# A change to a kernel

A Trainium2 kernel in raw Bass. Each change is traced through the code before it is run; then its result is given, and at the end why.

## The reference

~~~python
import numpy as np
import jax
import jax.numpy as jnp
def _softmax(x, axis=-1):
    return jax.nn.softmax(x, axis=axis)
def _gelu(x):
    return jax.nn.gelu(x, approximate=True)
def _silu(x):
    return jax.nn.silu(x)
def _sigmoid(x):
    return jax.nn.sigmoid(x)
def _layernorm(x, axis=-1, eps=1e-05):
    m = jnp.mean(x, axis=axis, keepdims=True)
    v = jnp.var(x, axis=axis, keepdims=True)
    return (x - m) / jnp.sqrt(v + eps)
def _scatter_add(tgt, idx, src, axis=0):
    return tgt.at[idx].add(src)
def _segment_sum(src, seg, n):
    return jax.ops.segment_sum(src, seg, n)
kernel_name = 'mk_cond_resid_d1_seqx_r2_f87d8e'
def setup_inputs(seed: int=0):
    np.random.seed(seed)
    _w = jnp.asarray
    def _rec_inputs():
        import jax
        import jax.numpy as jnp
        _rk = jax.random.key(seed)
        x = -7.109e-05 + 0.9999 * jax.random.normal(jax.random.fold_in(_rk, 1), (128, 128, 1024), jnp.float32)
        _lenS = 128 - jax.random.randint(jax.random.fold_in(_rk, 7), (128,), 0, max(1, 128 // 4) + 1, jnp.int32)
        _lenS2 = 128 - jax.random.randint(jax.random.fold_in(_rk, 8), (128,), 0, max(1, 128 // 4) + 1, jnp.int32)
        itok_B_0_7 = jax.random.randint(jax.random.fold_in(_rk, 11), (128,), 0, 8, jnp.int32)
        return (x, itok_B_0_7)
    x, itok_B_0_7 = _rec_inputs()
    def _L0_cond_setup():
        import jax, jax.numpy as jnp
        import numpy as np
        B, C, D, T, N_SUBJECTS = (128, 128, 128, 1024, 8)
        key = jax.random.key(seed)
        kx, ks, kw = jax.random.split(key, 3)
        x = jax.random.normal(kx, (B, C, T), dtype=jnp.float32)
        subjects = jax.random.randint(ks, (B,), 0, N_SUBJECTS, dtype=jnp.int64)
        weights = jax.random.normal(kw, (N_SUBJECTS, C, D), dtype=jnp.float32) * (1.0 / C ** 0.5)
        return {'x': x, 'subjects': subjects, 'weights': weights}
    _L0_cond_all = _L0_cond_setup()
    _L0_cond_in = {k: v for k, v in _L0_cond_all.items() if k in ('weights',)}
    del _L0_cond_all
    return {'x': x, 'itok_B_0_7': itok_B_0_7, 'L0_cond_weights': _L0_cond_in['weights']}
def reference(x, itok_B_0_7, L0_cond_weights):
    import jax
    import jax.numpy as jnp
    def _L0_cond_ref(x, subjects, weights):
        import jax, jax.numpy as jnp
        import numpy as np
        B, C, D, T, N_SUBJECTS = (128, 128, 128, 1024, 8)
        w = weights[subjects]
        out = jnp.einsum('bct,bcd->bdt', x, w)
        return out
    x = x + _L0_cond_ref(x, itok_B_0_7, L0_cond_weights)
    return x
_drawn_inputs = setup_inputs
def setup_inputs(seed=0):
    import zlib
    import numpy as np
    out = dict(_drawn_inputs(seed))
    spreads = {}
    factors = {}
    for name, (base, spread) in spreads.items():
        noise = np.random.default_rng([zlib.crc32(name.encode()), seed]).standard_normal(out[name].shape)
        drawn = base * np.exp(spread * noise) if base else spread * noise
        out[name] = jnp.asarray(drawn.astype(out[name].dtype))
    for name, factor in factors.items():
        out[name] = (out[name] * factor).astype(out[name].dtype)
    return out
~~~

## The kernel

This version passes the check below.

~~~python
import numpy as np
import concourse.bass as bass
from concourse import mybir
from contextlib import ExitStack
PSUM_BANK_COLS = 512
DMA_INC = 16
SLOTS = 8
PAIR = 2
PICK_AHEAD = 4
PRODUCTS = 2
LAST = 4
def subject_residual_kernel(nc, x, subjects, weights, out):
    f32, i32 = mybir.dt.float32, mybir.dt.int32
    B, C, T = x.shape
    S, _, D = weights.shape
    assert C == D == nc.NUM_PARTITIONS
    H, R = C // 2, 2
    TILES = B // 2
    LAPS, REST = divmod(TILES, SLOTS)
    assert REST == 0 and SLOTS % PRODUCTS == 0 and SLOTS >= 2 * PICK_AHEAD and PICK_AHEAD > PRODUCTS
    PAIRS, PAIR_SLOTS = TILES // PAIR, SLOTS // PAIR
    assert SLOTS % PAIR == 0 and LAST % PAIR == 0
    BANKS = T // PSUM_BANK_COLS
    SINGLE = (*range(PAIR), *range(TILES - LAST, TILES))
    SUBJECT_ROWS = 16
    def stores(pairs, place):
        return sum(PAIR if (pair * PAIR_SLOTS + place) * PAIR in SINGLE else 1 for pair in range(pairs))
    LOW, HIGH = slice(0, H), slice(H, C)
    EVEN, ODD = slice(0, H), slice(H, D)
    EVENS, ODDS = slice(0, S, 2), slice(1, S, 2)
    add = mybir.AluOpType.add
    x_of_pair = x.rearrange("(n j a) (h r) t -> n (a h) j (r t)", j=PAIR, a=2, r=R)
    out_of_pair = out.rearrange("(n j a) (h r) t -> n (a h) j (r t)", j=PAIR, a=2, r=R)
    with ExitStack() as ctx:
        x_ring = ctx.enter_context(nc.sbuf_tensor("x_ring", [C, SLOTS, R, T], f32))
        weight_halves = ctx.enter_context(nc.sbuf_tensor("weight_halves", [C, S // 2, R, D], f32))
        weight_bank = ctx.enter_context(nc.sbuf_tensor("weight_bank", [C, S, R, D], f32))
        weight_ring = ctx.enter_context(nc.sbuf_tensor("weight_ring", [C, SLOTS, R, D], f32))
        eye = ctx.enter_context(nc.sbuf_tensor("eye", [C, H], f32))
        subject_row = ctx.enter_context(nc.sbuf_tensor("subject_row", [SUBJECT_ROWS, B], i32))
        product = [[ctx.enter_context(nc.psum_tensor(f"product{i}_{a}", [D, T], f32)) for a in range(2)]
                   for i in range(PRODUCTS)]
        subjects_in = ctx.enter_context(nc.semaphore("subjects_in"))
        clamped = ctx.enter_context(nc.semaphore("clamped"))
        weights_in = ctx.enter_context(nc.semaphore("weights_in"))
        eye_zero = ctx.enter_context(nc.semaphore("eye_zero"))
        eye_low = ctx.enter_context(nc.semaphore("eye_low"))
        eye_high = ctx.enter_context(nc.semaphore("eye_high"))
        bank_low = ctx.enter_context(nc.semaphore("bank_low"))
        eyes_added = ctx.enter_context(nc.semaphore("eyes_added"))
        bank_high = ctx.enter_context(nc.semaphore("bank_high"))
        x_in = [ctx.enter_context(nc.semaphore(f"x_in{s}")) for s in range(PAIR_SLOTS)]
        x_out = [ctx.enter_context(nc.semaphore(f"x_out{s}")) for s in range(PAIR_SLOTS)]
        picked = ctx.enter_context(nc.semaphore("picked"))
        multiplied = ctx.enter_context(nc.semaphore("multiplied"))
        summed = ctx.enter_context(nc.semaphore("summed"))
        copied = ctx.enter_context(nc.semaphore("copied"))
        block = ctx.enter_context(nc.Block())
        @block.sync
        def _(sp):
            sp.dma_start(weight_halves[:, :, :, :],
                         weights.rearrange("(i a) (h r) d -> (a h) i (r d)", a=2, r=R)).then_inc(weights_in, DMA_INC)
            for pair in range(PAIRS):
                lap, place = divmod(pair, PAIR_SLOTS)
                if lap:
                    sp.wait_ge(x_out[place], stores(lap, place) * DMA_INC)
                sp.dma_start(x_ring[:, place * PAIR:(place + 1) * PAIR, :, :], x_of_pair[pair]).then_inc(x_in[place], DMA_INC)
        @block.gpsimd
        def _(pool):
            pool.memset(eye[:, :], 0.0).then_inc(eye_zero, 1)
            pool.wait_ge(eye_zero, 1)
            for begin, made in ((0, eye_low), (H, eye_high)):
                half = slice(begin, begin + H)
                pool.affine_select(eye[half, :], eye[half, :], pattern=[[-1, H]], base=0, channel_multiplier=1,
                                   compare_op=mybir.AluOpType.not_equal, fill=1.0).then_inc(made, 1)
        @block.vector
        def _(dve):
            def bank(half, source, subjects_of):
                return dve.tensor_copy(
                    weight_bank[half, subjects_of, :, :].rearrange("h i r (q k) -> h i r q k", q=2),
                    weight_halves[source, :, :, :].rearrange("h i r (k q) -> h i r q k", q=2))
            def add_eye(half, row, columns):
                cells = weight_bank[half, :, row, columns]
                return dve.tensor_tensor(cells, cells, eye[half, :].rearrange("h (s k) -> h s k", s=1).broadcast_to(
                    (H, S, H)), add)
            def subjects_of(tile):
                _, numbers = nc.values_load_multi_w_load_instructions(
                    subject_row[0:1, tile * 2:(tile + PICK_AHEAD) * 2], engines=(mybir.EngineType.DVE,), min_val=0,
                    max_val=S - 1, skip_runtime_bounds_check_because="DVE has clamped subject_row to 0 .. S - 1")
                return numbers
            def pick(slot, numbers):
                for subject, half in zip(numbers, (LOW, HIGH)):
                    done = dve.tensor_copy(weight_ring[half, slot, :, :], weight_bank[half, bass.ds(subject, 1), :, :])
                return done
            def sums(tile, slot):
                low, high = product[slot % PRODUCTS]
                dve.wait_ge(multiplied, tile + 1)
                dve.tensor_tensor(x_ring[LOW, slot, 0, :], low[LOW, :], x_ring[LOW, slot, 0, :], add)
                dve.tensor_tensor(x_ring[HIGH, slot, 1, :], high[HIGH, :], x_ring[HIGH, slot, 1, :], add).then_inc(summed, 1)
            dve.sem_inc(summed, PRODUCTS)
            dve.wait_ge(subjects_in, DMA_INC)
            dve.tensor_scalar(subject_row[0:1, :], subject_row[0:1, :], 0, S - 1, mybir.AluOpType.max,
                              mybir.AluOpType.min).then_inc(clamped, 1)
            dve.wait_ge(weights_in, DMA_INC)
            bank(LOW, LOW, EVENS)
            bank(LOW, HIGH, ODDS).then_inc(bank_low, 1)
            dve.wait_ge(eye_low, 1)
            dve.wait_ge(bank_low, 1)
            add_eye(LOW, 1, ODD)
            dve.wait_ge(eye_high, 1)
            dve.wait_ge(bank_high, 1)
            add_eye(HIGH, 0, EVEN).then_inc(eyes_added, 1)
            dve.wait_ge(eyes_added, 1)
            dve.wait_ge(clamped, 1)
            numbers = subjects_of(0)
            for tile in range(PICK_AHEAD):
                pick(tile, numbers[tile * 2:tile * 2 + 2]).then_inc(picked, 1)
            for tile in range(TILES):
                sums(tile, tile % SLOTS)
                ahead = tile + PICK_AHEAD
                if ahead < TILES:
                    if ahead % PICK_AHEAD == 0:
                        numbers = subjects_of(ahead)
                    own = ahead % PICK_AHEAD * 2
                    pick(ahead % SLOTS, numbers[own:own + 2])
        @block.scalar
        def _(act):
            def bank(half, source, subjects_of):
                return act.copy(
                    weight_bank[half, subjects_of, :, :].rearrange("h i r (q k) -> h i r q k", q=2),
                    weight_halves[source, :, :, :].rearrange("h i r (k q) -> h i r q k", q=2))
            def cross(tile, slot):
                low, high = product[slot % PRODUCTS]
                act.wait_ge(multiplied, tile + 1)
                act.copy(x_ring[LOW, slot, 1, :], low[HIGH, :])
                act.copy(x_ring[HIGH, slot, 0, :], high[LOW, :]).then_inc(copied, 1)
            def whole(tile):
                act.wait_ge(copied, tile + (PRODUCTS + 1))
                act.wait_ge(summed, tile + (PRODUCTS + 1))
            act.dma_start(subject_row[:, :], subjects.rearrange("(one b) -> one b", one=1).broadcast_to(
                (SUBJECT_ROWS, B))).then_inc(subjects_in, DMA_INC)
            act.sem_inc(copied, PRODUCTS)
            act.wait_ge(weights_in, DMA_INC)
            bank(HIGH, LOW, EVENS)
            bank(HIGH, HIGH, ODDS).then_inc(bank_high, 1)
            for tile in range(TILES):
                slot = tile % SLOTS
                place, j = divmod(slot, PAIR)
                cross(tile, slot)
                if tile in SINGLE:
                    whole(tile)
                    act.dma_start(out_of_pair[tile // PAIR, :, j, :], x_ring[:, slot, :, :]).then_inc(x_out[place], DMA_INC)
                elif j == PAIR - 1:
                    whole(tile)
                    act.dma_start(out_of_pair[tile // PAIR], x_ring[:, place * PAIR:(place + 1) * PAIR, :, :]).then_inc(
                        x_out[place], DMA_INC)
            for place in reversed(range(PAIR_SLOTS)):
                act.wait_ge(x_out[place], DMA_INC * stores(LAPS, place))
        @block.tensor
        def _(pe):
            def multiply(tile, slot, landed):
                pe.wait_ge(summed, tile + 1)
                pe.wait_ge(copied, tile + 1)
                if slot % PAIR == 0:
                    pe.wait_ge(x_in[slot // PAIR], landed)
                for n in range(BANKS):
                    cols = slice(n * PSUM_BANK_COLS, (n + 1) * PSUM_BANK_COLS)
                    for r in range(R):
                        for a, half in enumerate((LOW, HIGH)):
                            last = pe.matmul(product[slot % PRODUCTS][a][:, cols], weight_ring[half, slot, r, :],
                                             x_ring[half, slot, r, cols], start=r == 0, stop=r == R - 1,
                                             tile_position=(a * H, 0))
                last.then_inc(multiplied, 1)
            pe.wait_ge(picked, PRODUCTS)
            with pe.Fori(0, LAPS) as lap:
                for slot in range(SLOTS):
                    multiply(lap * SLOTS + slot, slot, lap * DMA_INC + DMA_INC)
def kernel(x, itok_B_0_7, L0_cond_weights):
    import concourse.bacc as bacc
    from concourse.bass_utils import run_bass_kernel_spmd
    nc = bacc.Bacc("TRN2", target_bir_lowering=False, num_devices=1)
    arrays = {"x": np.ascontiguousarray(x), "subjects": np.ascontiguousarray(itok_B_0_7),
              "weights": np.ascontiguousarray(L0_cond_weights)}
    given = [nc.dram_tensor(name, a.shape, mybir.dt.from_np(a.dtype), kind="ExternalInput").ap()
             for name, a in arrays.items()]
    out = nc.dram_tensor("out", arrays["x"].shape, mybir.dt.float32, kind="ExternalOutput").ap()
    subject_residual_kernel(nc, *given, out)
    return run_bass_kernel_spmd(nc, [arrays], core_ids=[0]).results[0]["out"]
~~~

## The check

Each version is built for the chip and then run in the instruction-level simulator with its race detector on. The run must end, and the outputs must be finite and agree with the reference within bounds. A version can fail by a data race, a semaphore race, a deadlock, NaN or inf, wrong values, a read of memory that it has not written, or a refusal by the build. The simulator fills memory that was never written with NaN and refuses most reads of bytes that still belong to an earlier tile. The race detector takes semaphore waits and drains, with what follows from them, as order. Queue order serves between TensorE's matmuls and transposes, except in the row-tile case below; on another engine it does not order a compute instruction's write after an earlier compute instruction's read, whatever the distance. It also counts as data races, when nothing orders them, two engines on one PSUM bank and 32-partition quadrant, reads included; two matmuls from different row tiles of one tiling mode into one bank and quadrant; and two Pool instructions in which different Q7 cores both read or both write the same 16 partitions, the cores being counted from each operand's start partition. A wait on an engine's compute instruction covers its earlier compute instructions. Most reads of SBUF or PSUM bytes last written under another tensor's name are refused, padding included.

## Change 1, to the kernel above

~~~diff
--- before.py
+++ after.py
@@ -4,11 +4,11 @@
 from contextlib import ExitStack
 PSUM_BANK_COLS = 512
 DMA_INC = 16
-SLOTS = 8
-PAIR = 2
+SLOTS = 16
+PLACE = 4
+LOADS_AHEAD = 3
 PICK_AHEAD = 4
 PRODUCTS = 2
-LAST = 4
 def subject_residual_kernel(nc, x, subjects, weights, out):
     f32, i32 = mybir.dt.float32, mybir.dt.int32
     B, C, T = x.shape
@@ -16,21 +16,22 @@
     assert C == D == nc.NUM_PARTITIONS
     H, R = C // 2, 2
     TILES = B // 2
-    LAPS, REST = divmod(TILES, SLOTS)
-    assert REST == 0 and SLOTS % PRODUCTS == 0 and SLOTS >= 2 * PICK_AHEAD and PICK_AHEAD > PRODUCTS
-    PAIRS, PAIR_SLOTS = TILES // PAIR, SLOTS // PAIR
-    assert SLOTS % PAIR == 0 and LAST % PAIR == 0
+    LAPS = TILES // SLOTS
+    assert TILES % SLOTS == 0 and SLOTS % PLACE == 0 and SLOTS % PRODUCTS == 0 and PICK_AHEAD > PRODUCTS
+    PLACES = SLOTS // PLACE
+    LOADS = ((0, 2), (2, 2), *((tile, PLACE) for tile in range(PLACE, TILES - PLACE, PLACE)), (TILES - 4, 2), (TILES - 2, 2))
+    STORES = ((0, 1), (1, 1), (2, 2), (4, 2), (6, 2), *((tile, PLACE) for tile in range(2 * PLACE, TILES - PLACE, PLACE)),
+              *((tile, 1) for tile in range(TILES - PLACE, TILES)))
     BANKS = T // PSUM_BANK_COLS
-    SINGLE = (*range(PAIR), *range(TILES - LAST, TILES))
     SUBJECT_ROWS = 16
-    def stores(pairs, place):
-        return sum(PAIR if (pair * PAIR_SLOTS + place) * PAIR in SINGLE else 1 for pair in range(pairs))
+    def stores_before(tile, place):
+        return sum(first < tile and first // PLACE % PLACES == place for first, _ in STORES)
     LOW, HIGH = slice(0, H), slice(H, C)
     EVEN, ODD = slice(0, H), slice(H, D)
     EVENS, ODDS = slice(0, S, 2), slice(1, S, 2)
     add = mybir.AluOpType.add
-    x_of_pair = x.rearrange("(n j a) (h r) t -> n (a h) j (r t)", j=PAIR, a=2, r=R)
-    out_of_pair = out.rearrange("(n j a) (h r) t -> n (a h) j (r t)", j=PAIR, a=2, r=R)
+    x_of_tile = x.rearrange("(n a) (h r) t -> (a h) n (r t)", a=2, r=R)
+    out_of_tile = out.rearrange("(n a) (h r) t -> (a h) n (r t)", a=2, r=R)
     with ExitStack() as ctx:
         x_ring = ctx.enter_context(nc.sbuf_tensor("x_ring", [C, SLOTS, R, T], f32))
         weight_halves = ctx.enter_context(nc.sbuf_tensor("weight_halves", [C, S // 2, R, D], f32))
@@ -49,8 +50,10 @@
         bank_low = ctx.enter_context(nc.semaphore("bank_low"))
         eyes_added = ctx.enter_context(nc.semaphore("eyes_added"))
         bank_high = ctx.enter_context(nc.semaphore("bank_high"))
-        x_in = [ctx.enter_context(nc.semaphore(f"x_in{s}")) for s in range(PAIR_SLOTS)]
-        x_out = [ctx.enter_context(nc.semaphore(f"x_out{s}")) for s in range(PAIR_SLOTS)]
+        x_in = [ctx.enter_context(nc.semaphore(f"x_in{s}")) for s in range(PLACES)]
+        x_out = [ctx.enter_context(nc.semaphore(f"x_out{s}")) for s in range(PLACES)]
+        x_second = ctx.enter_context(nc.semaphore("x_second"))
+        x_last = ctx.enter_context(nc.semaphore("x_last"))
         picked = ctx.enter_context(nc.semaphore("picked"))
         multiplied = ctx.enter_context(nc.semaphore("multiplied"))
         summed = ctx.enter_context(nc.semaphore("summed"))
@@ -60,11 +63,18 @@
         def _(sp):
             sp.dma_start(weight_halves[:, :, :, :],
                          weights.rearrange("(i a) (h r) d -> (a h) i (r d)", a=2, r=R)).then_inc(weights_in, DMA_INC)
-            for pair in range(PAIRS):
-                lap, place = divmod(pair, PAIR_SLOTS)
-                if lap:
-                    sp.wait_ge(x_out[place], stores(lap, place) * DMA_INC)
-                sp.dma_start(x_ring[:, place * PAIR:(place + 1) * PAIR, :, :], x_of_pair[pair]).then_inc(x_in[place], DMA_INC)
+            for i, (tile, count) in enumerate(LOADS):
+                slot = tile % SLOTS
+                place = slot // PLACE
+                if tile >= SLOTS:
+                    sp.wait_ge(x_out[place], stores_before(tile, place) * DMA_INC)
+                elif i == LOADS_AHEAD:
+                    sp.wait_ge(x_in[0], DMA_INC)
+                elif i > LOADS_AHEAD:
+                    sp.wait_ge(x_second, DMA_INC)
+                landed = x_second if tile == 2 else x_last if tile == TILES - 2 else x_in[place]
+                sp.dma_start(x_ring[:, slot:slot + count, :, :].rearrange("p s r t -> p s (r t)"),
+                             x_of_tile[:, tile:tile + count, :]).then_inc(landed, DMA_INC)
         @block.gpsimd
         def _(pool):
             pool.memset(eye[:, :], 0.0).then_inc(eye_zero, 1)
@@ -95,6 +105,10 @@
             def sums(tile, slot):
                 low, high = product[slot % PRODUCTS]
                 dve.wait_ge(multiplied, tile + 1)
+                if tile + PRODUCTS == 2:
+                    dve.wait_ge(x_second, DMA_INC)
+                if tile + PRODUCTS == TILES - 2:
+                    dve.wait_ge(x_last, DMA_INC)
                 dve.tensor_tensor(x_ring[LOW, slot, 0, :], low[LOW, :], x_ring[LOW, slot, 0, :], add)
                 dve.tensor_tensor(x_ring[HIGH, slot, 1, :], high[HIGH, :], x_ring[HIGH, slot, 1, :], add).then_inc(summed, 1)
             dve.sem_inc(summed, PRODUCTS)
@@ -143,26 +157,23 @@
             act.wait_ge(weights_in, DMA_INC)
             bank(HIGH, LOW, EVENS)
             bank(HIGH, HIGH, ODDS).then_inc(bank_high, 1)
-            for tile in range(TILES):
-                slot = tile % SLOTS
-                place, j = divmod(slot, PAIR)
-                cross(tile, slot)
-                if tile in SINGLE:
-                    whole(tile)
-                    act.dma_start(out_of_pair[tile // PAIR, :, j, :], x_ring[:, slot, :, :]).then_inc(x_out[place], DMA_INC)
-                elif j == PAIR - 1:
-                    whole(tile)
-                    act.dma_start(out_of_pair[tile // PAIR], x_ring[:, place * PAIR:(place + 1) * PAIR, :, :]).then_inc(
-                        x_out[place], DMA_INC)
-            for place in reversed(range(PAIR_SLOTS)):
-                act.wait_ge(x_out[place], DMA_INC * stores(LAPS, place))
+            for first, count in STORES:
+                for tile in range(first, first + count):
+                    cross(tile, tile % SLOTS)
+                whole(first + count - 1)
+                slot = first % SLOTS
+                act.dma_start(out_of_tile[:, first:first + count, :],
+                              x_ring[:, slot:slot + count, :, :].rearrange("p s r t -> p s (r t)")).then_inc(
+                    x_out[slot // PLACE], DMA_INC)
+            for place in range(PLACES):
+                act.wait_ge(x_out[place], DMA_INC * stores_before(TILES, place))
         @block.tensor
         def _(pe):
             def multiply(tile, slot, landed):
                 pe.wait_ge(summed, tile + 1)
                 pe.wait_ge(copied, tile + 1)
-                if slot % PAIR == 0:
-                    pe.wait_ge(x_in[slot // PAIR], landed)
+                if slot % PLACE == 0:
+                    pe.wait_ge(x_in[slot // PLACE], landed)
                 for n in range(BANKS):
                     cols = slice(n * PSUM_BANK_COLS, (n + 1) * PSUM_BANK_COLS)
                     for r in range(R):
~~~

### Trace

1. Hunks in the diff's order.
   - Constants: SLOTS goes from 8 to 16. PLACE=4 and LOADS_AHEAD=3 are new; PAIR and LAST are removed.
   - Geometry: LAPS, PLACES, the tables LOADS and STORES, `stores_before`, and the DRAM views `x_of_tile` and `out_of_tile`.
   - Semaphores: `x_in` and `x_out` per place of four slots; `x_second` and `x_last` are new.
   - SP: loads follow LOADS, with new waits and a chosen `landed` semaphore.
   - DVE `sums`: waits on `x_second` and `x_last` for two particular tiles.
   - ACT: stores follow STORES; the final waits use `stores_before(TILES, place)`.
   - PE: the `x_in` wait comes at every fourth slot.

2. Space and numbers. B=128, so TILES=64, LAPS=4, PLACES=4. Per partition `x_ring` takes 16·2·1024·4 = 131072 bytes, `weight_ring` 16384, `weight_bank` 8192 and `weight_halves` 4096, with under 1 KiB for the rest. That is about 157 KiB, far below the roughly 208 KiB usable that the Trainium skill gives in "SBUF — State Buffer".

3. Views. In `"(n a) (h r) t -> (a h) n (r t)"`, a steps C·T = 131072 elements and h steps 2048 with count 64. Since 64·2048 = 131072, (a h) merges into one step. (r t) is contiguous, on DRAM and in `x_ring[:, slot:slot + count, :, :].rearrange("p s r t -> p s (r t)")` alike. Shapes match: [128, count, 2048] on both sides. The partitions remain in dim 0.

4. The tables by hand.
   - LOADS: (0,2), (2,2), (4,4), (8,4), ..., (56,4), (60,2), (62,2).
   - STORES: (0,1), (1,1), (2,2), (4,2), (6,2), (8,4), ..., (56,4), (60,1), (61,1), (62,1), (63,1).
   - Both cover tiles 0 to 63 once, and no entry crosses the ring's end: 12+4=16, and tile 60 sits in slot 12.

5. Do the `x_in` counts fit PE? Place 0 receives loads 0, 16, 32, 48 (load 2 goes to `x_second`). Places 1 and 2 receive four each. Place 3 receives 12, 28, 44, 60 (load 62 goes to `x_last`). PE waits `lap * DMA_INC + DMA_INC`, that is 16, 32, 48, 64 at slots 0, 4, 8, 12. The counts agree.

6. Is tile 2 read before load 2 lands? `sums(0)` meets `tile + PRODUCTS == 2` and waits for `x_second`, then raises `summed` from 2 to 3. PE's tile 2 needs `pe.wait_ge(summed, tile + 1)`, which is 3. The read is ordered through DVE. Tile 3 follows on PE.

7. First trips on SP. Indexes 0, 1 and 2 (tiles 0, 2, 4) issue without a wait. Index 3 (tile 8) waits `x_in[0]` at 16, which load 0 alone supplies. Index 4 (tile 12) waits `x_second` at 16, which load 2 supplies. Load 16, the next increment of `x_in[0]`, comes after both in SP's program and after the stores of slots 0 to 3, so it cannot fill that count.

8. Ring reuse, first and middle trips. Load 16, place 0: `stores_before(16, 0)` counts firsts 0, 1, 2, so 48, all three stores of slots 0 to 3. Load 20, place 1: firsts 4 and 6, so 32. Load 24: first 8, so 16. Load 32: firsts 0, 1, 2, 16, so 64. Each full count covers exactly the stores issued before it for that place, so all data has left. The stores do not depend on the load that waits.

9. Last trips. Load 60 has slot 12, place 3: `first < tile and first // PLACE % PLACES == place` accepts 12, 28, 44, giving 3·16 = 48. Those stores precede tile 60, so this load issues.

   Load 62 has slot 14, place 14//4 = 3. Now `first < 62` with place 3 accepts 12, 28, 44 and also 60 and 61, because 60//4 = 15 and 61//4 = 15, and 15 % 4 = 3. The count is 5, so SP executes `sp.wait_ge(x_out[3], 80)`. Slots 14 and 15 were emptied by store 44, at 48; the extra 32 belong to stores of the same lap.

10. Can the stores of 60 and 61 happen before load 62? Store 60 follows `whole(60)`, which is `act.wait_ge(summed, tile + (PRODUCTS + 1))`, so `summed` ≥ 63. `summed` begins at 2 and gains one per `sums`, so 63 arrives only when `sums(60)` ends. `sums(60)` meets `tile + PRODUCTS == TILES - 2` (62 = 62) and first runs `dve.wait_ge(x_last, DMA_INC)`. Only `landed = ... x_last if tile == TILES - 2` raises `x_last`, and that is load 62.

    The circle is: SP's load 62 waits for store 60; ACT's store 60 waits for `sums(60)`; DVE's `sums(60)` waits for `x_last`; `x_last` waits for load 62. `x_out[3]` stops at 48 against 80.

11. Does anything else supply those counts? `x_out[3]` is raised only by ACT's stores in slots 12 to 15, and the remaining stores, 61 to 63, are behind store 60 in ACT's program. No other instruction increments `x_last`. The cycle therefore does not depend on timing.

12. Remaining places. `copied` and `summed` keep their old meaning, and product banks still alternate by `slot % PRODUCTS`, with 16 even. `pick` into `ahead % SLOTS` overwrites the weights of tile ahead−16, already multiplied before `sums(tile)` was passed. Grouped stores of four call `whole` on the last tile, whose `summed` and `copied` counts cover the earlier three. No race or illegal operand appears on the way to tile 60.

13. Weighing. The operands are legal, the space fits, and tiles 0 to 59 are ordered. The wait for 80 on `x_out[3]` before load 62 closes a cycle on every schedule, so the run is forecast to stop near the end, with SP, DVE, ACT and then PE blocked.

Verdict before the run: it deadlocks (chance of passing: 3 in 100).

### Result

The version deadlocked.

~~~text
DeadlockException: Deadlock detected!
simulate(): machine quiescent with 13 timeline(s) still parked — deadlock:
  Core 0: ACT waits for DVE, DVE waits for SP, SP waits for ACT.
  The program has branches, so an instruction said to be still to come may never run.
  Core 0: ACT is stuck at I-1848 (DMACopy, kernel.py:165): summed (Sem121) is 62 and must be >= 63. DVE I-1592 (TensorTensor, kernel.py:113) would add 1, but comes 1 instruction after I-1591, where DVE is stuck; 3 more instructions would add to it.
  Core 0: DVE is stuck at I-1591 (TensorTensor, kernel.py:112): x_last (Sem118) is 0 and must be >= 16. SP I-85 (DMACopy, kernel.py:76) would add 16, but SP is stuck at it.
  Core 0: SP is stuck
~~~

## Trying a fix

Steps 9 and 10 found this circle: ACT's store of tile 60 lacks `summed` 63 (it is 62), DVE's `sums(60)` lacks `x_last` 16 (it is 0), and SP's load 62 must raise it. The message is cut at SP; its blocking wait is likely `x_out[3]` at 80.

~~~diff
--- before.py
+++ after.py
@@ -68,5 +68,5 @@
                 place = slot // PLACE
                 if tile >= SLOTS:
-                    sp.wait_ge(x_out[place], stores_before(tile, place) * DMA_INC)
+                    sp.wait_ge(x_out[place], stores_before(tile - SLOTS + count, place) * DMA_INC)
                 elif i == LOADS_AHEAD:
                     sp.wait_ge(x_in[0], DMA_INC)
~~~

The bound becomes the end of the previous lap's tiles in the load's slots. Load 62 counts firsts below 48: 12, 28 and 44, so 48 instead of 80. Loads 16, 20, 24, 32 and 60 keep 48, 32, 16, 64 and 48. Stores 60 and 61 cannot fill load 62's count, since `sums(60)` waits for that load. The final waits are untouched. The remaining risk is a hidden fault in the last four tiles, which have not run; it looks small. Chance of passing: 93 in 100.

The patched version passed the check.

The run confirms that a wait for 48 in place of 80 breaks the circle; it was not run on a chip. The patch cures the fault and gives up no part of the change. SP's 80, marked "likely", came from code. The forecast's "last four tiles, which have not run" is false: with `summed` at 62, `cross(60)` already precedes ACT's stuck store, so tile 60's matmuls had run. No other place needs mending.

## Why change 1 failed

A wait before a refill must cover the stores that emptied the load's slots, and must count no store that itself depends on that load. `stores_before(tile, place)` breaks this at load 62, the second load into place 3 in the last lap. Before the change, `stores(lap, place)` counted earlier laps only. A chip would hang too (not run): the Trainium skill's "Debugging Trainium Hangs" names unsatisfiable semaphore waits as a cause, and this circle does not depend on timing.

The trace in hindsight. Steps 9 and 10 decided it: the count of five stores, then the path from store 60 through `sums(60)` to `x_last`. Step 11's claim that nothing else raises `x_last` holds: DVE only waits on it, and only the load whose `landed` is `x_last` increments it. The failing run settles the deadlock; step 12's absence of races is supported by the patched version's pass in the simulator, which says nothing of a chip.

To carry over. For each load that refills part of a ring, check that its wait covers the stores that emptied its slots and counts none that depends on that very load, as a store of the same lap may.
